# A change to a kernel

A Trainium2 kernel in Tile for eight cores. Each change is traced through the code before it is run; then its result is given, and at the end why.

## The inputs

From the reference program:

~~~python
kernel_name = 'mk_decoder_postln_d1_seqx_r4_d3e54d'
~~~

The reference program's inputs, by name, type and shape, before any split over the cores:

~~~text
x: bfloat16 [8, 256, 512]
ctx_2048: bfloat16 [8, 256, 512]
L0_attn_Wi: bfloat16 [512, 512]
L0_attn_Wf: bfloat16 [512, 512]
L0_attn_Wg: bfloat16 [512, 512]
L0_attn_w_norm: bfloat16 [512]
L0_attn_Wo: bfloat16 [512, 512]
L0_xattn_w: bfloat16 [512]
L0_xattn_u: bfloat16 [512]
L0_ffn_w_gate_up: bfloat16 [2816, 512]
L0_ffn_w_down: bfloat16 [512, 1408]
~~~

## The kernel

This version passes the check below.

~~~python
import concourse.bass as bass
import concourse.tile as tile
from concourse import mybir
BF = mybir.dt.bfloat16
FP16 = mybir.dt.float16
FP = mybir.dt.float32
ALU = mybir.AluOpType
ACT = mybir.ActivationFunctionType
AX = mybir.AxisListType
ALL = ("core_a", "core_b", "hbm")
NEG = -1.0e38
MAGIC = 1536.0
QMAX = 127.0
ORDER = """
spin xTp table0 wf0p xT wf1p wf0 wm0 pf10 wf1 pf00 wm1 wi0p wi1p wm2 wi0 pf01 s3 r3 pf11 wi1 wr1 wr0
wc1 pi00 wr2 wc0 gf0 pv m4 pi01 gf1 wd0 wg0p gi0 wc2 wd1 pm vT wg1p wg0 nw hB0 uw pi10 wd2 hA0 wg1
pi11 hs0 wcon pg00 gi1 pg01 m5a hB1 wo1p gg0 hc m5 wo0p hA1 wo10 xg0 pb pg10 wo01 wo11 sq0 hs1 pg11
wo00 ws0p gg1 va0 po0 s4 tv0 ws0 r4 rv0 xg1 sq1 table1 ws1p xp0 va1 cTp tv1 po1 a0bn rv1 ws1 a0ag
wr3 a0v a0nm a0pw xp1 cT x10 wc3 a1bn wd3 +5 pk0 a1ag kd0 a1v a1nm a1pw +2 ws2p os0 x11 ws2 +3 pk1
bc arrive d0 kd1 oc ea0 aa0 os1 ed0 A0 pB0 ra0 d1 qs0 ps0 ea1 rr0 aa1 ed1 pc qc den0 A1 rvv0 pB1 nu0
ld0 qs1 rd0 ra1 y0 ps1 +27 py0 b0bn rr1 b0ag b0v den1 b0pw b0nm rvv1 ld1 x20 nu1 rd1 am0 table2 y1
sx0 +14 py1 rx0 qx0 er0 qc0_ b1bn pq0 qT0 b1ag +2 G00 b1v b1nm b1pw U00 x21 sl00 G01 uc00 am1 h00
G02 sl01 sx1 rx1 U02 er1 qx1 hm00 sl02 G03 qc1_ h02 pq1 hm02 sl03 U03 qT1 U01 uc03 h03 G11 uc01 U11
h01 hm03 sl11 G10 uc11 hm01 h11 U10 m20 sl10 uh0 sh0 G12 rh0 rq02 rq01 rq00 h10 U12 sl12 cl02 cl01
hm10 ph01 uc12 cl00 G13 hm11 ev01 h12 ph00 sl13 ph02 ev00 U13 ev02 hm12 pd01 h13 hm13 pd00 m21 uh1
sh1 rh1 rq11 pd02 rq12 rq10 cl11 cl12 cl10 ph11 xf0 ph12 ev11 c0bn ev12 +2 pd11 c0ag c0v c0nm c0pw
ph10 o0 ev10 send0 +3 pd10 pd12 xf1 c1s2 c1nm c1t c1v c1pw o1 send1
"""
PLACE = """
spin@PE xTp@PE table0@ACT wf0p@PE xT@DVE wf1p@PE wf0@DVE wm0@DVE pf10@PE wf1@DVE pf00@PE wm1@DVE
wi0p@PE wi1p@PE wm2@DVE wi0@ACT pf01@PE s3@DVE r3@DVE pf11@PE wi1@ACT wr1@DVE wr0@POOL wc1@DVE
pi00@PE wr2@POOL wc0@DVE gf0@ACT pv@PE m4@DVE pi01@PE gf1@ACT wd0@POOL wg0p@PE gi0@ACT wc2@DVE
wd1@POOL pm@PE vT@DVE wg1p@PE wg0@ACT nw@DVE hB0@DVE uw@POOL pi10@PE wd2@POOL hA0@DVE wg1@ACT
pi11@PE hs0@DVE wcon@POOL pg00@PE gi1@ACT pg01@PE m5a@ACT hB1@DVE wo1p@PE gg0@ACT hc@DVE m5@DVE
wo0p@PE hA1@POOL wo10@ACT xg0@DVE pb@PE pg10@PE wo01@DVE wo11@ACT sq0@POOL hs1@DVE pg11@PE wo00@ACT
ws0p@PE gg1@ACT va0@PE po0@PE s4@DVE tv0@DVE ws0@ACT r4@DVE rv0@POOL xg1@DVE sq1@DVE table1@ACT
ws1p@PE xp0@DVE va1@PE cTp@PE tv1@DVE po1@PE a0bn@DVE rv1@POOL ws1@ACT a0ag@DVE wr3@ACT a0v@DVE
a0nm@DVE a0pw@POOL xp1@DVE cT@ACT x10@POOL wc3@DVE a1bn@DVE wd3@POOL pk0@PE a1ag@DVE kd0@ACT a1v@DVE
a1nm@DVE a1pw@POOL ws2p@PE os0@DVE x11@POOL ws2@ACT pk1@PE bc@POOL d0@DVE kd1@ACT oc@DVE ea0@DVE
aa0@ACT os1@DVE ed0@ACT A0@ACT pB0@DVE ra0@ACT d1@POOL qs0@DVE ps0@DVE ea1@ACT rr0@ACT aa1@DVE
ed1@ACT pc@DVE qc@DVE den0@DVE A1@ACT rvv0@DVE pB1@DVE nu0@POOL ld0@ACT qs1@DVE rd0@ACT ra1@ACT
y0@DVE ps1@DVE py0@PE b0bn@DVE rr1@ACT b0ag@DVE b0v@DVE den1@DVE b0pw@POOL b0nm@DVE rvv1@DVE ld1@ACT
x20@DVE nu1@POOL rd1@ACT am0@DVE table2@ACT y1@DVE sx0@DVE py1@PE rx0@DVE qx0@DVE er0@DVE qc0_@DVE
b1bn@DVE pq0@PE qT0@DVE b1ag@DVE G00@PE b1v@DVE b1nm@DVE b1pw@POOL U00@PE x21@DVE sl00@ACT G01@PE
uc00@ACT am1@DVE h00@POOL G02@PE sl01@ACT sx1@DVE rx1@DVE U02@PE er1@DVE qx1@POOL hm00@DVE sl02@ACT
G03@PE qc1_@DVE h02@DVE pq1@PE hm02@DVE sl03@ACT U03@PE qT1@DVE U01@PE uc03@ACT h03@POOL G11@PE
uc01@ACT U11@PE h01@POOL hm03@DVE sl11@ACT G10@PE uc11@ACT hm01@DVE h11@POOL U10@PE m20@DVE sl10@ACT
uh0@DVE sh0@DVE G12@PE rh0@DVE rq02@DVE rq01@ACT rq00@POOL h10@DVE U12@PE sl12@ACT cl02@POOL
cl01@DVE hm10@DVE ph01@PE uc12@ACT cl00@DVE G13@PE hm11@DVE ev01@ACT h12@POOL ph00@PE sl13@ACT
ph02@PE ev00@DVE U13@PE ev02@ACT hm12@DVE pd01@PE h13@DVE hm13@DVE pd00@PE m21@DVE uh1@DVE sh1@DVE
rh1@DVE rq11@DVE pd02@PE rq12@POOL rq10@ACT cl11@DVE cl12@DVE cl10@POOL ph11@PE xf0@DVE ph12@PE
ev11@ACT c0bn@DVE ev12@ACT pd11@PE c0ag@DVE c0v@DVE c0nm@DVE c0pw@POOL ph10@PE o0@DVE ev10@ACT
send0@POOL pd10@PE pd12@PE xf1@DVE c1s2@ACT c1nm@DVE c1t@DVE c1v@DVE c1pw@POOL o1@POOL send1@POOL
"""
STATS = {'a0': 'bn', 'a1': 'bn', 'b0': 'bn', 'b1': 'bn', 'c0': 'bn'}
def input_shard_spec():
    return {
        "x": (ALL, None, None),
        "ctx_2048": (ALL, None, None),
        "L0_ffn_w_gate_up": (ALL, None),
        "L0_ffn_w_down": (ALL, None),
    }
def kernel(tc, ins, outs):
    nc = tc.nc
    x, ctx = ins["x"], ins["ctx_2048"]
    wi, wf, wg, wo = (ins["L0_attn_" + n] for n in ("Wi", "Wf", "Wg", "Wo"))
    wn, ww, wu = ins["L0_attn_w_norm"], ins["L0_xattn_w"], ins["L0_xattn_u"]
    w1, w2 = ins["L0_ffn_w_gate_up"], ins["L0_ffn_w_down"]
    out = outs[0]
    V, S, G, T = nc.vector, nc.scalar, nc.gpsimd, nc.tensor
    with (
        tc.sbuf_pool(name="const", bufs=1) as cp,
        tc.psum_pool(name="pmm", bufs=5) as pmm,
        tc.psum_pool(name="ptp", bufs=2) as ptp,
        tc.psum_pool(name="psm", bufs=1) as psm,
        tc.sbuf_pool(name="work", bufs=2) as wp,
    ):
        def rows(w):
            return w.rearrange("(t p) d -> p t d", p=128)
        xt = cp.tile([128, 2, 512], BF, name="xt")
        raw = {n: cp.tile([128, 4, 512], BF, name="raw" + n) for n in "figo"}
        w1r = cp.tile([128, 3, 512], BF, name="w1r")
        w2r = cp.tile([128, 768], BF, name="w2r")
        ct_ = cp.tile([128, 2, 512], BF, name="ct_")
        vec = cp.tile([12, 128], BF, name="vec")
        A, B = nc.sync.dma_start, nc.scalar.dma_start
        def half(nm, w, h):
            return dict(out=raw[nm][:, 2 * h : 2 * h + 2, :], in_=rows(w[h * 256 : (h + 1) * 256, :]))
        A(out=xt[:], in_=rows(x[0]))
        B(**half("f", wf, 0))
        A(**half("f", wf, 1))
        B(out=w1r[:, 0:2, :], in_=rows(w1[0:256, :]))
        A(out=w1r[0:96, 2, :], in_=w1[256:352, :])
        B(**half("i", wi, 0))
        A(**half("i", wi, 1))
        B(**half("g", wg, 0))
        A(**half("g", wg, 1))
        for k, w in enumerate((wn, ww, wu)):
            A(out=vec[4 * k : 4 * k + 4, :], in_=w[:].rearrange("(t p) -> t p", p=128))
        A(out=w2r[0:64, :], in_=w2[:, 0:768])
        A(out=w2r[64:128, 0:640], in_=w2[:, 768:1408])
        A(out=raw["o"][:], in_=rows(wo[:, :]))
        A(out=ct_[:], in_=rows(ctx[0]))
        ops = {}
        class Op:
            pass
        ENGINE = dict(e.split("@") for e in PLACE.split())
        def op(name, eng, ns, deps, fn, take=None, free=(), at=0, two=1):
            o = Op()
            o.alts = dict(zip(eng.split("/"), ns if isinstance(ns, tuple) else (ns,)))
            o.eng = ENGINE.get(name, eng.split("/")[0])
            o.name, o.fn, o.take, o.free, o.at, o.two = name, fn, take, free, at, two
            o.deps = [d for d in deps if d]
            ops[name] = o
        t_ = {}
        def W2(name, tag, shape, dt):
            t_[name] = wp.tile(shape, dt, tag=tag, name=tag)
            return t_[name]
        def psum(pool, name, shape, dt):
            p = dict(mm=pmm, tp=ptp, sm=psm)[pool]
            t_[name] = p.tile(shape, dt, tag=name if pool == "sm" else pool, name=name)
            return t_[name]
        smt = psm.tile([128, 512], FP, name="smt")
        spun, va, pb = smt[:, 0:256], [smt[:, 256:257], smt[:, 272:273]], smt[:, 288:289]
        pv, pm = smt[:, 304:316], smt[0:1, 384:512]
        def evac(name, dst, src):
            (V.tensor_copy if ops[name].eng == "DVE" else S.copy)(dst, src)
        def affine(name, dst, src, scale, bias):
            e = ops[name].eng
            if e == "ACT":
                S.activation(dst, src, ACT.Copy, bias=bias, scale=scale)
            else:
                (V if e == "DVE" else G).tensor_scalar(dst, src, scale, bias, ALU.mult, ALU.add)
        def pair(name, dst, a, b, f):
            (V if ops[name].eng == "DVE" else G).tensor_tensor(dst, a, b, f)
        def clip(name, a):
            e = V if ops[name].eng == "DVE" else G
            e.tensor_scalar(a, a, MAGIC + QMAX, MAGIC - QMAX, ALU.min, ALU.max)
        def flat(a):
            return a.rearrange("p a b -> p (a b)")
        def tpose(dst_psum, src, idt):
            p = src.shape[0]
            T.transpose(dst_psum, src, idt[0:p, 0:p])
        def absmax(dst, src):
            V.tensor_reduce(dst, src, AX.X, ALU.max, apply_absolute_value=True)
        def ident(dt, name):
            i = cp.tile([128, 128], dt, name=name)
            G.memset(i[:], 1.0)
            G.affine_select(
                out=i[:], in_=i[:], compare_op=ALU.is_equal, fill=0.0,
                base=0, pattern=[[-1, 128]], channel_multiplier=1,
            )
            return i
        def const(shape, dt, name, value, eng=None):
            t = cp.tile(shape, dt, name=name)
            (eng or V).memset(t[:], value)
            return t
        warm = const([128, 256], BF, "warm", 0.0)
        idb = ident(BF, "idb")
        idh = ident(FP16, "idh")
        ones = const([128, 1], BF, "ones", 1.0)
        onesh = const([128, 1], FP16, "onesh", 1.0)
        one1 = const([1, 1], BF, "one1", 1.0)
        mhalf = const([128, 1], FP, "mhalf", -0.5)
        c40 = const([128, 1], FP, "c40", 40.0)
        m3 = const([128, 3], FP, "m3", 1.0)
        V.memset(w2r[64:128, 640:768], 0.0)
        s3, r3 = (cp.tile([128, 3], FP, name=n) for n in ("s3", "r3"))
        s4, r4 = (cp.tile([128, 1], FP, name=n) for n in ("s4", "r4"))
        wh = cp.tile([128, 3, 512], FP16, name="wh")
        wh2 = cp.tile([128, 768], FP16, name="wh2")
        m4 = cp.tile([128, 1], BF, name="m4")
        m5a = cp.tile([1, 128], BF, name="m5a")
        m5 = cp.tile([1, 2, 64], BF, name="m5")
        xT = cp.tile([128, 4, 256], BF, name="xT")
        cT = cp.tile([128, 4, 256], BF, name="cT")
        vT = cp.tile([128, 12], FP, name="vT")
        nw = cp.tile([128, 4], FP, name="nw")
        uw = cp.tile([128, 4], FP, name="uw")
        WT = {nm: cp.tile([128, 4, 512], BF, name="wT" + nm) for nm in "fig"}
        WT["o"] = cp.tile([128, 4, 512], FP16, name="wTo")
        wsend = cp.tile([128, 2112], BF, name="wsend")
        wrecv = cp.tile([128, 8, 2112], BF, name="wrecv")
        orecv = [cp.tile([128, 8, 512], BF, name=f"orecv{c}") for c in range(2)]
        W = 130
        def scan_tiles(nm, dt0, dt1, dto):
            d0 = [None] * 2
            d1 = [None] * 2
            o = [None] * 2
            for c in range(2):
                d0[c] = cp.tile([128, 4, W], dt0, name=f"{nm}d0{c}") if dt0 else None
                d1[c] = cp.tile([128, 4, W], dt1, name=f"{nm}d1{c}")
                o[c] = cp.tile([128, 4 * W + 4], dto, name=f"{nm}o{c}")
                if dt0:
                    G.memset(d0[c][:, :, 0:2], 0.0)
                G.memset(d1[c][:, :, 0:2], NEG if nm == "o" else 0.0)
            return d0, d1, o
        hA, hB, hO = scan_tiles("h", FP, FP, FP16)
        _, oB, oO = scan_tiles("o", None, FP, FP)
        pA, pB, pO = scan_tiles("p", FP, BF, BF)
        _, qB, qO = scan_tiles("q", None, BF, BF)
        wcon = cp.tile([128, 4, W], FP, name="wcon")
        G.memset(wcon[:, :, 0:1], NEG)
        G.memset(wcon[:, :, 1:2], 0.0)
        def cur(o):
            return o[:, 1 : 1 + 4 * W].rearrange("p (a b) -> p a b", a=4)[:, :, 2:W]
        def prev(o):
            return o[:, 2 : 2 + 4 * W].rearrange("p (a b) -> p a b", a=4)[:, :, 0:128]
        def last(o):
            return o[:, 1 : 1 + 4 * W].rearrange("p (a b) -> p a b", a=4)[:, :, W - 1 : W]
        def scan(o, a, b, init, op0, op1):
            V.tensor_tensor_scan(o[:, 1 : 1 + 4 * W], flat(a[:]), flat(b[:]), init, op0, op1)
        def data(t):
            return t[:, :, 2:W]
        def turn(name, dep, at, src, dst, eng, ns, cold):
            def tp():
                p = psum("tp", name + "p", [128, 4, 256], BF)
                for c in range(2):
                    for k in range(4):
                        tpose(p[:, k, c * 128 : (c + 1) * 128], src[:, c, k * 128 : (k + 1) * 128], idb)
            op(name + "p", "PE", 856 if cold else 530, dep, tp, take="tp", at=at)
            op(name, eng, ns, [name + "p"],
               lambda: evac(name, dst[:], t_[name + "p"][:]), free=(name + "p",))
        op("spin", "PE", 2135, [], lambda: spin(10), at=0)
        turn("xT", ["spin"], 2650, xt, xT, "DVE", 598, True)
        turn("cT", [], 11600, ct_, cT, "ACT/DVE", (904, 598), False)
        def spin(n, after=None):
            if after:
                a = t_[after][:]
                a = a[:, 0, 0:1] if len(a.shape) == 3 else a[:, 0:1]
                w = {FP: mhalf, BF: ones, FP16: onesh}[a.dtype]
                T.matmul(smt[0:1, 352:353], w[:], a, start=True, stop=True)
            for _ in range(int(n)):
                T.matmul(spun, warm[:, 0:128], warm[:], start=True, stop=True)
        def wtrans(nm, h, at, eng):
            key = f"w{nm}{h}"
            def tp():
                p = psum("tp", key + "p", [128, 4, 256], BF)
                for e in range(2):
                    for k in range(4):
                        tpose(
                            p[:, k, e * 128 : (e + 1) * 128],
                            raw[nm][:, 2 * h + e, k * 128 : (k + 1) * 128], idb,
                        )
            op(key + "p", "PE", 856 if key == "wf0" else 640 if key == "wf1" else 530, [], tp, take="tp", at=at)
            op(key, eng, (904, 598) if eng[0] == "A" else (598, 904), [key + "p"],
               lambda: evac(key, WT[nm][:, :, h * 256 : (h + 1) * 256], t_[key + "p"][:]),
               free=(key + "p",))
        for nm, h, at, eng in (
            ("f", 0, 3400, "ACT/DVE"), ("f", 1, 4200, "ACT/DVE"), ("i", 0, 6150, "ACT/DVE"),
            ("i", 1, 6900, "DVE/ACT"), ("g", 0, 7750, "DVE/ACT"), ("g", 1, 8550, "ACT/DVE"),
        ):
            wtrans(nm, h, at, eng)
        def vecs():
            T.matmul(pv, vec[:], idb[0:12, 0:12], start=True, stop=True)
        op("pv", "PE", 115, [], vecs, at=8800)
        op("vT", "DVE", 77, ["pv"], lambda: V.tensor_copy(vT[:], pv))
        op("nw", "DVE", 70, ["vT"], lambda: V.tensor_scalar(nw[:], vT[:, 0:4], -1.0, None, ALU.mult))
        def wcons():
            for k in range(4):
                G.tensor_copy(wcon[:, k, 2:W], vT[:, 4 + k : 5 + k].to_broadcast([128, 128]))
        def uws():
            G.tensor_tensor(uw[:], vT[:, 4:8], vT[:, 8:12], ALU.add)
            G.tensor_scalar(uw[:], uw[:], -1.0, 40.0, ALU.mult, ALU.add)
        op("wcon", "POOL", 920, ["vT"], wcons)
        op("uw", "POOL", 407, ["vT"], uws)
        def wo_tp(h):
            p = psum("tp", f"wo{h}p", [128, 2, 512], BF)
            for kk in range(2):
                for e in range(4):
                    k = 2 * h + kk
                    tpose(
                        p[:, kk, e * 128 : (e + 1) * 128],
                        raw["o"][:, e, k * 128 : (k + 1) * 128], idb,
                    )
        def wo_ev(name, h, kk):
            k = 2 * h + kk
            src, dst = t_[f"wo{h}p"][:, kk, :], WT["o"][:, k, :]
            if ops[name].eng == "DVE":
                V.tensor_scalar(dst, src, nw[:, k : k + 1], None, ALU.mult)
            else:
                S.activation(dst, src, ACT.Copy, scale=nw[:, k : k + 1])
        for h in range(2):
            op(f"wo{h}p", "PE", 530, [], lambda h=h: wo_tp(h), take="tp", at=10750)
            for kk, eng in enumerate(("DVE/ACT", "ACT/DVE")):
                op(f"wo{h}{kk}", eng, (571, 392) if kk else (392, 571), [f"wo{h}p", "nw"],
                   lambda h=h, kk=kk: wo_ev(f"wo{h}{kk}", h, kk), free=(f"wo{h}p",))
        row3 = (128, 128, 96)
        def w1_int(t):
            r = row3[t]
            affine(f"wr{t}", wh[0:r, t, :], w1r[0:r, t, :], r3[0:r, t : t + 1], MAGIC)
        def deq(name, dst, src, s):
            (V if ops[name].eng == "DVE" else G).tensor_scalar(dst, src, -MAGIC, s, ALU.add, ALU.mult)
        def w1_deq(t):
            r = row3[t]
            deq(f"wd{t}", w1r[0:r, t, :], wh[0:r, t, :], s3[0:r, t : t + 1])
        for t in range(3):
            op(f"wm{t}", "DVE", 602, [], lambda t=t: absmax(m3[0 : row3[t], t : t + 1], w1r[0 : row3[t], t, :]),
               at=(5050, 5050, 5350)[t])
            op(f"wr{t}", "ACT/DVE/POOL", (613, 263, 640), ["r3"], lambda t=t: w1_int(t))
            op(f"wc{t}", "DVE/POOL", (202, 1880), [f"wr{t}"], lambda t=t: clip(f"wc{t}", wh[0 : row3[t], t, :]))
            op(f"wd{t}", "POOL/DVE", (640, 263), [f"wc{t}"], lambda t=t: w1_deq(t))
        op("s3", "DVE", 70, ["wm0", "wm1", "wm2"],
           lambda: V.tensor_scalar(s3[:], m3[:], 1.0 / QMAX, 1e-8, ALU.mult, ALU.max))
        op("r3", "DVE", 88, ["s3"], lambda: V.reciprocal(r3[:], s3[:]))
        def w1_tp(h):
            p = psum("tp", f"ws{h}p", [128, 2, 352], BF)
            for kk in range(2):
                k = 2 * h + kk
                for rt in range(3):
                    tpose(
                        p[:, kk, rt * 128 : rt * 128 + row3[rt]],
                        w1r[0 : row3[rt], rt, k * 128 : (k + 1) * 128], idb,
                    )
        for h in range(2):
            op(f"ws{h}p", "PE", 330, ["wd0", "wd1", "wd2"], lambda h=h: w1_tp(h), take="tp")
            op(f"ws{h}", "ACT/DVE", (638, 436), [f"ws{h}p"],
               lambda h=h: evac(f"ws{h}", wsend[:, h * 704 : (h + 1) * 704], flat(t_[f"ws{h}p"][:])),
               free=(f"ws{h}p",))
        def w2_pm():
            T.matmul(pm, m4[:], idb[:], start=True, stop=True)
        def w2_m5():
            V.tensor_tensor(
                m5[:], m5a[:, 0:64].unsqueeze(1).to_broadcast([1, 2, 64]),
                m5a[:, 64:128].unsqueeze(1).to_broadcast([1, 2, 64]), ALU.max,
            )
        def w2_pb():
            T.matmul(pb, flat(m5[:]), one1[:], start=True, stop=True)
        def w2_tp():
            p = psum("tp", "ws2p", [128, 6, 128], BF)
            for j in range(6):
                tpose(p[:, j, :], w2r[:, j * 128 : (j + 1) * 128], idb)
        op("m4", "DVE", 869, [], lambda: absmax(m4[:], w2r[:]), at=9150)
        op("pm", "PE", 150, ["m4"], w2_pm)
        op("m5a", "ACT", 158, ["pm"], lambda: S.copy(m5a[:], pm))
        op("m5", "DVE", 135, ["m5a"], w2_m5)
        op("pb", "PE", 100, ["m5"], w2_pb)
        op("s4", "DVE", 65, ["pb"],
           lambda: V.tensor_scalar(s4[:], pb, 1.0 / QMAX, 1e-8, ALU.mult, ALU.max))
        op("r4", "DVE", 75, ["s4"], lambda: V.reciprocal(r4[:], s4[:]))
        op("wr3", "ACT/DVE/POOL", (827, 329, 900), ["r4"],
           lambda: affine("wr3", wh2[:], w2r[:], r4[:], MAGIC))
        op("wc3", "DVE/POOL", (269, 2600), ["wr3"], lambda: clip("wc3", wh2[:]))
        op("wd3", "POOL/DVE", (900, 329), ["wc3"], lambda: deq("wd3", w2r[:], wh2[:], s4[:]))
        op("ws2p", "PE", 330, ["wd3"], w2_tp, take="tp")
        op("ws2", "ACT/DVE", (638, 436), ["ws2p"],
           lambda: evac("ws2", wsend[:, 1408:2112], flat(t_["ws2p"][:])[:, 0:704]), free=("ws2p",))
        def bcast():
            cc.remote_dma_broadcast_einops(
                wrecv[:], wsend[:], remote_sem=cc.sems[0], repeat="R p f -> S p R f"
            )
            cc.wait_inc(cc.sems[0], 16, acquire=[wrecv[:]])
        op("bc", "POOL", 10, ["ws0", "ws1", "ws2"], bcast)
        def ln_ops(pre, src, dep, dst, name, eng, free=(), summed=True):
            g = lambda n: t_[pre + n][:]
            small = ("s2", "nm", "t", "v", "rs", "nb")
            made = {}
            def target():
                return made.setdefault(0, dst()) if not made else made[0]
            def junk():
                return flat(t_["sq" + pre[1]][:]) if pre[0] == "a" else target()
            def sq():
                for n in small:
                    W2(pre + n, "l" + n, [128, 1], FP)
                S.activation(junk(), src(), ACT.Square, accum_out=g("s2"))
            def total():
                W2(pre + "s1", "ls1", [128, 1], FP)
                S.activation(junk(), src(), ACT.Copy, accum_out=g("s1"))
            def bn():
                for n in small:
                    W2(pre + n, "l" + n, [128, 1], FP)
                V.bn_stats(W2(pre + "st", "lst", [128, 6], FP)[:], src())
            if STATS.get(pre) == "bn":
                op(pre + "bn", "DVE", 602, dep, bn)
                op(pre + "ag", "DVE", 75, [pre + "bn"],
                   lambda: V.bn_aggr(W2(pre + "mv", "lmv", [128, 2], FP)[:], g("st")))
                op(pre + "v", "DVE", 69, [pre + "ag"],
                   lambda: V.tensor_scalar(g("v"), g("mv")[:, 1:2], 1e-5, None, ALU.add))
                op(pre + "nm", "DVE", 69, [pre + "ag"],
                   lambda: V.tensor_scalar(g("nm"), g("mv")[:, 0:1], -1.0, None, ALU.mult))
            else:
                if not summed:
                    op(pre + "s1", "ACT", 613, dep, total)
                    dep = [pre + "s1"]
                op(pre + "s2", "ACT", 613, dep, sq)
                op(pre + "nm", "DVE", 69, dep + [pre + "s2"],
                   lambda: V.tensor_scalar(g("nm"), g("s1"), -1.0 / 512, None, ALU.mult))
                op(pre + "t", "DVE", 69, [pre + "s2"],
                   lambda: V.tensor_scalar(g("t"), g("s2"), 1.0 / 512, 1e-5, ALU.mult, ALU.add))
                op(pre + "v", "DVE", 130, [pre + "t", pre + "nm"],
                   lambda: V.scalar_tensor_tensor(g("v"), g("nm"), g("nm"), g("t"), ALU.mult,
                                                  ALU.subtract, reverse1=True))
            op(pre + "pw", "POOL", 505, [pre + "v"],
               lambda: G.tensor_tensor(g("rs"), g("v"), mhalf[:], ALU.pow))
            def apply():
                if ops[name].eng != "ACT":
                    e = V if ops[name].eng == "DVE" else G
                    e.tensor_scalar(target(), src(), g("nm"), g("rs"), ALU.add, ALU.mult)
                else:
                    S.activation(target(), src(), ACT.Identity, bias=g("nb"), scale=g("rs"))
            to_act = ENGINE.get(name, eng) == "ACT"
            if to_act:
                op(pre + "nb", "DVE", 70, [pre + "pw"],
                   lambda: V.tensor_tensor(g("nb"), g("nm"), g("rs"), ALU.mult))
            op(name, "DVE/ACT" if free else "DVE/ACT/POOL", (720, 664) if free else (456, 706, 660),
               [pre + "nm"] + [pre + "nb" if to_act else pre + "pw"], apply, free=free)
            if name not in ENGINE:
                ops[name].eng = eng
        def proj(c, nm, h):
            key = f"p{nm}{c}"
            if h == 0:
                psum("mm", key + "0", [128, 4, 128], FP)
            for e in (2 * h, 2 * h + 1):
                for k in range(4):
                    T.matmul(
                        t_[key + "0"][:, e, :], WT[nm][:, k, e * 128 : (e + 1) * 128],
                        xT[:, k, c * 128 : (c + 1) * 128],
                        start=(k == 0), stop=(k == 3),
                    )
        def gate(c, nm):
            src = t_[f"p{nm}{c}0"][:]
            if nm == "f":
                S.activation(data(hA[c]), src, ACT.Tanh, scale=0.5)
            elif nm == "i":
                S.activation(data(hB[c]), src, ACT.Silu)
            else:
                S.activation(W2(f"sg{c}", "sg", [128, 4, 128], FP16)[:], src, ACT.Silu)
        def hgrn(c):
            for nm in "fig":
                for h in range(2):
                    op(f"p{nm}{c}{h}", "PE", 530, ["xT", f"w{nm}{h}", f"p{nm}{c}0" if h else None],
                       lambda nm=nm, h=h: proj(c, nm, h), take=None if h else "mm")
                op(f"g{nm}{c}", "ACT", 478, [f"p{nm}{c}1", "table0"], lambda nm=nm: gate(c, nm),
                   free=(f"p{nm}{c}0",))
            op(f"hB{c}", "DVE", 602, [f"gf{c}", f"gi{c}"],
               lambda: V.scalar_tensor_tensor(
                   data(hB[c]), data(hA[c]), 1.0, data(hB[c]), ALU.subtract, ALU.mult))
            op(f"hA{c}", "DVE/POOL/ACT", (335, 577, 520), [f"hB{c}"],
               lambda: affine(f"hA{c}", data(hA[c]), data(hA[c]), 0.5, 0.5))
            if c:
                op("hc", "DVE", 71, ["hs0"], lambda: V.tensor_copy(hB[1][:, :, 1:2], last(hO[0])))
            op(f"hs{c}", "DVE", 1132, [f"hA{c}", f"hB{c}", "hc" if c else None],
               lambda: scan(hO[c], hA[c], hB[c], 0.0, ALU.mult, ALU.add))
            def xg():
                pair(f"xg{c}", W2(f"xg{c}", "xg", [128, 4, 128], FP16)[:], cur(hO[c]), t_[f"sg{c}"][:], ALU.mult)
            op(f"xg{c}", "DVE/POOL", (335, 1110), [f"hs{c}", f"gg{c}"], xg)
            def sq():
                d, a = W2(f"sq{c}", "sq", [128, 4, 128], BF)[:], t_[f"xg{c}"][:]
                if ops[f"sq{c}"].eng == "ACT":
                    S.square(d, a)
                else:
                    pair(f"sq{c}", d, a, a, ALU.mult)
            op(f"sq{c}", "ACT/DVE/POOL", (520, 335, 1110), [f"xg{c}"], sq)
            def po():
                p = psum("mm", f"po{c}", [128, 512], FP)
                for e in range(4):
                    T.matmul(p[:], t_[f"xg{c}"][:, e, :], WT["o"][:, e, :], start=(e == 0), stop=(e == 3))
            def pvar():
                for e in range(4):
                    T.matmul(va[c], t_[f"sq{c}"][:, e, :], ones[:], start=(e == 0), stop=(e == 3))
            def tv():
                V.tensor_scalar(W2(f"tv{c}", "tv", [128, 1], FP)[:], va[c], 1.0 / 512, 4e-5, ALU.mult, ALU.add)
            def rv():
                G.tensor_tensor(W2(f"rv{c}", "rv", [128, 1], FP)[:], t_[f"tv{c}"][:], mhalf[:], ALU.pow)
            def xp():
                V.scalar_tensor_tensor(
                    W2(f"xp{c}", "xp", [128, 512], FP)[:], t_[f"po{c}"][:], t_[f"rv{c}"][:], xt[:, c, :],
                    ALU.mult, ALU.add, accum_out=W2(f"a{c}s1", "ls1", [128, 1], FP)[:])
            op(f"po{c}", "PE", 1060, [f"xg{c}"] + [f"wo{h}{k}" for h in range(2) for k in range(2)], po, take="mm")
            op(f"va{c}", "PE", 80, [f"sq{c}"], pvar)
            op(f"tv{c}", "DVE", 65, [f"va{c}"], tv)
            op(f"rv{c}", "POOL", 505, [f"tv{c}"], rv)
            op(f"xp{c}", "DVE", 663, [f"po{c}", f"rv{c}"], xp, free=(f"po{c}",))
            def dst():
                return W2(f"x1{c}", "x1", [128, 512], FP16)[:]
            ln_ops(f"a{c}", lambda: t_[f"xp{c}"][:], [f"xp{c}"], dst, f"x1{c}", "DVE")
        def wkv(c):
            F4 = [128, 4, 128]
            def pk():
                p = psum("tp", f"pk{c}", F4, FP16)
                for k in range(4):
                    tpose(p[:, k, :], t_[f"x1{c}"][:, k * 128 : (k + 1) * 128], idh)
            op(f"pk{c}", "PE", 260, [f"x1{c}"], pk, take="tp")
            op(f"kd{c}", "ACT/DVE", (478, 598), [f"pk{c}"], lambda: evac(f"kd{c}", data(oB[c]), t_[f"pk{c}"][:]), free=(f"pk{c}",))
            if c:
                for n, b, o in (("o", oB, oO), ("q", qB, qO), ("p", pB, pO)):
                    op(n + "c", "DVE", 71, [n + "s0"], lambda b=b, o=o: V.tensor_copy(b[1][:, :, 1:2], last(o[0])))
            op(f"os{c}", "DVE", 1132, [f"kd{c}", "wcon", "oc" if c else None],
               lambda: scan(oO[c], oB[c], wcon, NEG, ALU.max, ALU.add))
            op(f"d{c}", "DVE/POOL", (602, 1110), [f"os{c}"],
               lambda: pair(f"d{c}", W2(f"d{c}", "d", F4, FP)[:], data(oB[c]), prev(oO[c]), ALU.subtract))
            def ea():
                e = W2(f"ea{c}", "ea", F4, FP)[:]
                if ops[f"ea{c}"].eng == "DVE":
                    V.tensor_scalar(e, t_[f"d{c}"][:], 0.0, None, ALU.min)
                else:
                    S.activation(e, t_[f"d{c}"][:], ACT.Relu, scale=-1.0)
            def aa():
                a = W2(f"aa{c}", "aa", F4, FP)[:]
                if ops[f"aa{c}"].eng == "DVE":
                    V.tensor_scalar(a, t_[f"d{c}"][:], 0.0, None, ALU.max)
                else:
                    S.activation(a, t_[f"d{c}"][:], ACT.Relu)
            op(f"ea{c}", "DVE/ACT", (335, 520), [f"d{c}"], ea)
            op(f"aa{c}", "ACT/DVE", (520, 335), [f"d{c}"], aa)
            def ra():
                r = W2(f"ra{c}", "ra", F4, FP)
                for k in range(4):
                    S.activation(r[:, k, :], t_[f"d{c}"][:, k, :], ACT.Relu, bias=uw[:, k : k + 1], scale=-1.0)
            op(f"ra{c}", "ACT", 1626, [f"d{c}", "uw"], ra)
            op(f"ed{c}", "ACT", 520, [f"ea{c}", "table1"],
               lambda: S.activation(data(qB[c]), t_[f"ea{c}"][:], ACT.Exp,
                                    scale=1.0 if ops[f"ea{c}"].eng == "DVE" else -1.0))
            op(f"A{c}", "ACT", 520, [f"aa{c}", "table1"],
               lambda: S.activation(data(pA[c]), t_[f"aa{c}"][:], ACT.Exp, scale=-1.0))
            op(f"rr{c}", "ACT", 613, [f"ra{c}", "table1"],
               lambda: S.activation(W2(f"rr{c}", "rr", F4, BF)[:], t_[f"ra{c}"][:], ACT.Exp, bias=c40[:], scale=-1.0))
            vv = cT[:, :, c * 128 : (c + 1) * 128]
            op(f"pB{c}", "DVE/POOL", (335, 1110), [f"ed{c}", "cT"],
               lambda: pair(f"pB{c}", data(pB[c]), data(qB[c]), vv, ALU.mult))
            op(f"qs{c}", "DVE", 1132, [f"A{c}", f"ed{c}", "qc" if c else None],
               lambda: scan(qO[c], pA[c], qB[c], 0.0, ALU.mult, ALU.add))
            op(f"ps{c}", "DVE", 1132, [f"A{c}", f"pB{c}", "pc" if c else None],
               lambda: scan(pO[c], pA[c], pB[c], 0.0, ALU.mult, ALU.add))
            op(f"den{c}", "DVE/POOL", (335, 1110), [f"qs{c}", f"rr{c}"],
               lambda: pair(f"den{c}", W2(f"den{c}", "den", F4, BF)[:], prev(qO[c]), t_[f"rr{c}"][:], ALU.add))
            op(f"ld{c}", "ACT", 520, [f"den{c}", "table1"],
               lambda: S.activation(t_[f"ra{c}"][:], t_[f"den{c}"][:], ACT.Ln))
            op(f"rd{c}", "ACT", 520, [f"ld{c}", "table1"],
               lambda: S.activation(t_[f"den{c}"][:], t_[f"ra{c}"][:], ACT.Exp, scale=-1.0))
            op(f"rvv{c}", "POOL/DVE", (1110, 335), [f"rr{c}", "cT"],
               lambda: pair(f"rvv{c}", W2(f"nu{c}", "nu", F4, BF)[:], t_[f"rr{c}"][:], vv, ALU.mult))
            op(f"nu{c}", "DVE/POOL", (335, 1110), [f"ps{c}", f"rvv{c}"],
               lambda: pair(f"nu{c}", t_[f"nu{c}"][:], prev(pO[c]), t_[f"nu{c}"][:], ALU.add))
            op(f"y{c}", "DVE/POOL", (335, 1110), [f"nu{c}", f"rd{c}"],
               lambda: pair(f"y{c}", t_[f"nu{c}"][:], t_[f"nu{c}"][:], t_[f"den{c}"][:], ALU.mult))
            def py():
                p = psum("mm", f"py{c}", [128, 512], FP)
                T.matmul(p[:], idh[:], t_[f"x1{c}"][:], start=True, stop=False)
                for k in range(4):
                    T.matmul(
                        p[:, k * 128 : (k + 1) * 128], t_[f"nu{c}"][:, k, :], idb[:],
                        start=False, stop=(k == 3),
                    )
            op(f"py{c}", "PE", 600, [f"y{c}"], py, take="mm")
            def dst():
                return W2(f"x2{c}", "x2", [128, 512], FP)[:]
            ln_ops(f"b{c}", lambda: t_[f"py{c}"][:], [f"py{c}"], dst, f"x2{c}", "ACT",
                   free=(f"py{c}",), summed=False)
        def w2col(k):
            return 1408 + 128 * (k % 6) + 64 * (k // 6)
        PARTS = ((0, 4), (4, 8), (8, 11))
        def ffn(c):
            g = lambda n: t_[n + str(c)]
            def am():
                for n in ("m", "sx", "rx", "er", "m2", "uh", "rh", "sh"):
                    W2(n + str(c), n, [128, 1], FP)
                W2(f"hm{c}", "hm", [128, 4], FP)
                absmax(g("m")[:], g("x2")[:])
            op(f"am{c}", "DVE", 602, [f"x2{c}"], am)
            op(f"sx{c}", "DVE", 69, [f"am{c}"],
               lambda: V.tensor_scalar(g("sx")[:], g("m")[:], 1.0 / QMAX, 1e-8, ALU.mult, ALU.max))
            op(f"rx{c}", "DVE", 75, [f"sx{c}"], lambda: V.reciprocal(g("rx")[:], g("sx")[:]))
            op(f"er{c}", "DVE", 69, [f"rx{c}"],
               lambda: V.tensor_scalar(g("er")[:], g("rx")[:], 1e-8, None, ALU.mult))
            op(f"qx{c}", "ACT/DVE/POOL", (613, 396, 660), [f"rx{c}"],
               lambda: affine(f"qx{c}", W2(f"qx{c}", "qx", [128, 512], FP16)[:], g("x2")[:], g("rx")[:], MAGIC))
            op(f"qc{c}_", "DVE/POOL", (202, 1880), [f"qx{c}"], lambda: clip(f"qc{c}_", g("qx")[:]))
            def pq():
                p = psum("tp", f"pq{c}", [128, 4, 128], FP16)
                for k in range(4):
                    tpose(p[:, k, :], g("qx")[:, k * 128 : (k + 1) * 128], idh)
            op(f"pq{c}", "PE", 260, [f"qc{c}_"], pq, take="tp")
            def unbias(name, dst, src):
                if ops[name].eng == "DVE":
                    V.tensor_scalar(dst, src, -MAGIC, None, ALU.add)
                else:
                    S.activation(dst, src, ACT.Copy, bias=-MAGIC)
            op(f"qT{c}", "DVE/ACT", (331, 478), [f"pq{c}"],
               lambda: unbias(f"qT{c}", W2(f"qT{c}", "sq", [128, 4, 128], BF)[:], g("pq")[:]),
               free=(f"pq{c}",))
            def up(j, nm, r):
                if nm == "G":
                    psum("mm", f"U{c}{j}", [128, 352], FP)
                    psum("mm", f"G{c}{j}", [128, 352], FP)
                p = t_[f"{nm}{c}{j}"]
                for k in range(4):
                    T.matmul(
                        p[:], g("qT")[:, k, :], wrecv[:, r, k * 352 : (k + 1) * 352],
                        start=(k == 0), stop=(k == 3),
                    )
            def sl(j):
                S.activation(W2(f"sl{c}{j}", "sl", [128, 352], FP)[:], t_[f"G{c}{j}"][:], ACT.Silu, scale=g("sx")[:])
            def hh(j):
                if f"h{c}" not in t_:
                    W2(f"h{c}", "h", [128, 1408], FP)
                u = t_[("uc" if by_pool(j) else "U") + f"{c}{j}"]
                pair(f"h{c}{j}", g("h")[:, j * 352 : (j + 1) * 352], t_[f"sl{c}{j}"][:], u[:], ALU.mult)
            def by_pool(j):
                return ENGINE.get(f"h{c}{j}") == "POOL"
            def uc(j):
                S.copy(W2(f"uc{c}{j}", "uc", [128, 352], FP)[:], t_[f"U{c}{j}"][:])
            for j in range(4):
                op(f"G{c}{j}", "PE", 700, [f"qT{c}", "arrive"], lambda j=j: up(j, "G", j), take="mm", two=2)
                op(f"U{c}{j}", "PE", 700, [f"qT{c}", "arrive", f"G{c}{j}"], lambda j=j: up(j, "U", 4 + j))
                op(f"sl{c}{j}", "ACT", 438, [f"G{c}{j}", "table2"], lambda j=j: sl(j), take="sl", free=(f"G{c}{j}",))
                if by_pool(j):
                    op(f"uc{c}{j}", "ACT", 344, [f"U{c}{j}"], lambda j=j: uc(j), take="uc", free=(f"U{c}{j}",))
                op(f"h{c}{j}", "DVE/POOL", (435, 790), [f"sl{c}{j}", (f"uc{c}{j}" if by_pool(j) else f"U{c}{j}")],
                   lambda j=j: hh(j), free=(f"uc{c}{j}" if by_pool(j) else f"U{c}{j}", f"sl{c}{j}"))
                op(f"hm{c}{j}", "DVE", 435, [f"h{c}{j}"],
                   lambda j=j: absmax(g("hm")[:, j : j + 1], g("h")[:, j * 352 : (j + 1) * 352]))
            op(f"m2{c}", "DVE", 73, [f"hm{c}{j}" for j in range(4)],
               lambda: V.tensor_reduce(g("m2")[:], g("hm")[:], AX.X, ALU.max))
            op(f"uh{c}", "DVE", 130, [f"m2{c}", f"er{c}"],
               lambda: V.tensor_scalar(g("uh")[:], g("m2")[:], 1.0 / QMAX, g("er")[:], ALU.mult, ALU.max))
            op(f"rh{c}", "DVE", 75, [f"uh{c}"], lambda: V.reciprocal(g("rh")[:], g("uh")[:]))
            op(f"sh{c}", "DVE", 130, [f"uh{c}"],
               lambda: V.tensor_scalar(g("sh")[:], g("uh")[:], g("sx")[:], None, ALU.mult))
            def rounded(n):
                lo, hi = PARTS[n]
                q = W2(f"qh{c}{n}", f"qh{n}", [128, (hi - lo) * 128], FP16)[:]
                src = g("h")[:, lo * 128 : hi * 128]
                affine(f"rq{c}{n}", q, src, g("rh")[:], MAGIC)
            def ph(n):
                lo, hi = PARTS[n]
                p = psum("tp", f"ph{c}{n}", [128, hi - lo, 128], FP16)
                for k in range(hi - lo):
                    tpose(p[:, k, :], t_[f"qh{c}{n}"][:, k * 128 : (k + 1) * 128], idh)
            def ev(n):
                lo, hi = PARTS[n]
                d = W2(f"hT{c}{n}", f"hT{n}", [128, hi - lo, 128], BF)[:]
                unbias(f"ev{c}{n}", d, t_[f"ph{c}{n}"][:])
            def pd(n):
                lo, hi = PARTS[n]
                if n == 1:
                    psum("mm", f"pd{c}1", [128, 512], FP)
                for k in range(lo, hi):
                    T.matmul(
                        t_[f"pd{c}1"][:].rearrange("p (r o) -> p r o", r=8), t_[f"hT{c}{n}"][:, k - lo, :],
                        wrecv[:, :, w2col(k) : w2col(k) + 64],
                        start=(k == 4), stop=(k == 10),
                    )
            for n in range(3):
                k = (512, 512, 384)[n]
                op(f"rq{c}{n}", "ACT/DVE/POOL", (186 + k * 5 // 6, 130 + k * 25 // 48, 130 + k * 52 // 50), [f"rh{c}"], lambda n=n: rounded(n))
                op(f"cl{c}{n}", "DVE/POOL", (69 + k * 25 // 96, 100 + k * 7 // 2), [f"rq{c}{n}"],
                   lambda n=n: clip(f"cl{c}{n}", t_[f"qh{c}{n}"][:]))
                op(f"ph{c}{n}", "PE", 260, [f"cl{c}{n}"], lambda n=n: ph(n), take="tp")
                op(f"ev{c}{n}", "DVE/ACT", (64 + k * 25 // 48, 51 + k * 5 // 6), [f"ph{c}{n}"],
                   lambda n=n: ev(n), free=(f"ph{c}{n}",))
            op(f"pd{c}1", "PE", 1060, [f"ev{c}1", "arrive"], lambda: pd(1), take="mm")
            op(f"pd{c}0", "PE", 1060, [f"ev{c}0", f"pd{c}1"], lambda: pd(0))
            op(f"pd{c}2", "PE", 790, [f"ev{c}2", f"pd{c}0"], lambda: pd(2))
            op(f"xf{c}", "DVE", 663, [f"pd{c}2", f"sh{c}"],
               lambda: V.scalar_tensor_tensor(
                   W2(f"xf{c}", "xp", [128, 512], FP)[:], t_[f"pd{c}1"][:], g("sh")[:], g("x2")[:],
                   ALU.mult, ALU.add, accum_out=W2(f"c{c}s1", "ls1", [128, 1], FP)[:]), free=(f"pd{c}1",))
            def dst():
                return W2(f"o{c}", "o", [128, 512], BF)[:]
            ln_ops(f"c{c}", lambda: t_[f"xf{c}"][:], [f"xf{c}"], dst, f"o{c}", "DVE")
            def gather():
                cc.remote_dma_broadcast_einops(
                    orecv[c][:], t_[f"o{c}"][:], remote_sem=cc.sems[1 + c], repeat="R p f -> S p R f"
                )
                cc.wait_inc(cc.sems[1 + c], 16, acquire=[orecv[c][:]])
                nc.sync.dma_start(
                    out=out[:, c * 128 : (c + 1) * 128, :].rearrange("b p d -> p b d"),
                    in_=orecv[c][:],
                )
            op(f"send{c}", "POOL", 10, [f"o{c}"], gather)
        op("table0", "ACT", 1283, [], lambda: S.preload_act_table_set("silu_and_others"), at=2892)
        hgrn(0)
        hgrn(1)
        op("table1", "ACT", 1283, [f"g{n}{c}" for n in "fig" for c in range(2)],
           lambda: S.preload_act_table_set("natural_log_exp_and_others"))
        wkv(0)
        wkv(1)
        op("table2", "ACT", 1283, ["rd0", "rd1"], lambda: S.preload_act_table_set("silu_and_others"))
        op("arrive", "ARR", 13400, ["bc"], lambda: None)
        ffn(0)
        ffn(1)
        order = ORDER.split()
        with tc.collective(
            replica_groups=[list(range(8))],
            shared_outs=[wrecv[:], orecv[0][:], orecv[1][:]], sems=3,
        ) as cc:
            with tc.manual_schedule(engines={
                mybir.EngineType.PE, mybir.EngineType.Activation, mybir.EngineType.DVE,
                mybir.EngineType.Pool,
            }):
                for n in order:
                    if n[0] == "+":
                        spin(*n[1:].split("@"))
                    else:
                        ops[n].fn()
~~~

## The check

Each version is built for the chip and then run in the instruction-level simulator with its race detector on. The run must end, and the outputs must be finite and agree with the reference within bounds. A version can fail by a data race, a semaphore race, a deadlock, NaN or inf, wrong values, a read of memory that it has not written, or a refusal by the build. The simulator fills memory that was never written with NaN and refuses most reads of bytes that still belong to an earlier tile. Tile gives a tile its slot at its first write; tiles of one tag take their slots in the order in which the code first writes them, while other ready work may be reordered; a deadlock over slots is found when the kernel is built.

## Change 1, to the kernel above

~~~diff
--- before.py
+++ after.py
@@ -1,6 +1,7 @@
 import concourse.bass as bass
 import concourse.tile as tile
 from concourse import mybir
+from concourse.libnrt import PhysicalAddress, get_dma_mask_from_physical, logical_to_physical_core_id
 BF = mybir.dt.bfloat16
 FP16 = mybir.dt.float16
 FP = mybir.dt.float32
@@ -660,10 +661,18 @@
                 return W2(f"o{c}", "o", [128, 512], BF)[:]
             ln_ops(f"c{c}", lambda: t_[f"xf{c}"][:], [f"xf{c}"], dst, f"o{c}", "DVE")
             def gather():
-                cc.remote_dma_broadcast_einops(
-                    orecv[c][:], t_[f"o{c}"][:], remote_sem=cc.sems[1 + c], repeat="R p f -> S p R f"
-                )
-                cc.wait_inc(cc.sems[1 + c], 16, acquire=[orecv[c][:]])
+                sem = cc.sems[1 + c]
+                for arm in tc.SwitchCoreId([mybir.EngineType.Pool]):
+                    rank = arm.logical % 8
+                    phys = [logical_to_physical_core_id(arm.logical - rank + r, arm.node_id_4) for r in range(8)]
+                    to = PhysicalAddress.from_phys(phys[0])
+                    masks = [get_dma_mask_from_physical(p, phys[0]) for p in phys]
+                    cc.remote_dma(
+                        orecv[c][:, rank, :], t_[f"o{c}"][:], remote_sem=sem,
+                        pid=to.pnc, routing_id=to.rid, dma_engine_mask=masks[rank],
+                    )
+                    if rank == 0:
+                        cc.wait_inc(sem, sum(m.bit_count() for m in masks), acquire=[orecv[c][:]])
                 nc.sync.dma_start(
                     out=out[:, c * 128 : (c + 1) * 128, :].rearrange("b p d -> p b d"),
                     in_=orecv[c][:],
~~~

### Trace

1. Hunks, in order.
 - Import hunk: adds `PhysicalAddress`, `get_dma_mask_from_physical` and `logical_to_physical_core_id`. No buffer is touched.
 - `gather()` hunk: removes `remote_dma_broadcast_einops` into `orecv[c][:]` and the wait of 16 that every core ran on `cc.sems[1 + c]`. It adds a Pool-only switch over core ids, one `remote_dma` per arm from `o{c}` to `orecv[c][:, rank, :]` at `phys[0]`, and a `wait_inc` in the rank 0 arm alone.
 - Left as context: `nc.sync.dma_start(out=out[:, c * 128 : (c + 1) * 128, :]..., in_=orecv[c][:])`, after the `for arm` loop.

2. Imports and names. The three imported names are used only in `gather`. The result of `get_dma_mask_from_physical` is an integer, since `m.bit_count()` is called on it. `rank`, `phys`, `to` and `masks` are set within one arm before use. `sem` is set before the loop and `c` is the argument of `ffn`, so no late binding arises: `ffn(0)` and `ffn(1)` each have their own `c`. The interfaces of these helpers are not printed.

3. Shapes of the new transfer. `orecv[c]` is `[128, 8, 512]` BF, so `orecv[c][:, rank, :]` is `[128, 512]` BF: 1024 bytes per partition at byte `rank * 1024`. `o{c}` is `W2(f"o{c}", "o", [128, 512], BF)`, also 1024 bytes. Rank 0 fills bytes 0 to 1023, rank 3 fills 3072 to 4095, rank 7 fills 7168 to 8191. The eight slices are disjoint and cover the 8192 bytes of the tile. Dim 0 is the partition dim with 128 rows on both sides, and the dtypes are equal, so no cast is asked for. This place closes on its arithmetic.

4. Who is the destination? `arm.logical - rank + r` with `rank = arm.logical % 8` gives the eight members of the group. For logical 0 the list is 0..7; for logical 3, 3-3+r = 0..7; for logical 7, 0..7 again. `to = PhysicalAddress.from_phys(phys[0])`, and `pid=to.pnc, routing_id=to.rid` name that core in every arm. So core 3 writes core 0's slice 3, core 7 writes core 0's slice 7, and core 0 writes its own slice 0. No line of `gather` sends to a core of rank 1 to 7.

5. Semaphore count on rank 0. Each sender uses `dma_engine_mask=masks[rank]`, where `masks` is computed from the same `phys` in every arm. The wait is for `sum(m.bit_count() for m in masks)`. If a send posts one increment per engine in its mask, as the Trainium skill's DMA page describes for engines that finish independently, the sum is exactly the full count of all eight senders. The old constant was 16 for eight senders of a broadcast, two each; with two bits per mask the new sum is also 16. The print does not show the mask widths, but the sum follows them. Could a partial count meet the wait? The wait asks for the whole total, so a missing increment from any sender keeps it closed. The two chunks use `sems[1]` and `sems[2]`, with `sems[0]` for `bc`, so no semaphore is shared between transfers.

6. Source side. `o0` and `o1` are two tiles of tag `"o"` in a pool with `bufs=2`, so chunk 1 does not reuse chunk 0's slot. `send{c}` follows `o{c}` in `ORDER`, and the read of `t_[f"o{c}"][:]` in each arm is an ordinary traced read of that tile. Nothing writes either tile afterwards. A hang from the sends is not seen: ranks 1 to 7 no longer wait for anything on these semaphores.

7. Rank 0, by hand. The Pool arm sends slice 0, then waits for the total with `acquire=[orecv[c][:]]`; afterwards the sync DMA reads the eight filled slices into rows `c*128..c*128+127` for all eight batches. The wait runs on Pool and the copy on sync, and Tile orders the copy after the acquire, which is the access of `orecv[c]` in that arm. For c=0 and c=1 core 0's output is complete and right.

8. Rank 3 and rank 7, by hand. Is any byte of their own `orecv[c]` written before the copy? The tile is made by `cp.tile([128, 8, 512], BF, name=f"orecv{c}")`; no memset touches it, in contrast to the scan tiles. The only former writer was the broadcast, which put all eight slices on every core, and it is removed. The new `remote_dma` in their arm targets `phys[0]`, not themselves, and even `orecv[c][:, 3, :]` on core 3 stays unwritten. The condition `if rank == 0:` skips their wait.

9. Do ranks 1 to 7 run the output copy? `SwitchCoreId([mybir.EngineType.Pool])` covers Pool only, and the `nc.sync.dma_start` is dedented out of the loop, so every core executes it. On core 3 it moves 128 x 8192 bytes of never written SBUF into `out`, once for each chunk. The simulator's fill makes these bytes NaN, so the whole `out` of seven cores is NaN. A race is not the name for it, as no writer exists there.

10. Could that be harmless? It would be if only core 0's `out` were compared; `input_shard_spec` names inputs only, and no printed line limits the output to one core. In the code before the change every core wrote a full `out`. The check says the outputs must be finite, and it also objects to reading memory not written.

11. Weighing. Shapes, slices, semaphore totals and source lifetime close. The fault certain on every schedule is the copy of unwritten `orecv[c]` on ranks 1 to 7. A DMA carries the fill on to the output, so NaN in `out` is the likeliest form, with a refused read of unwritten memory second. What remains open is whether only core 0's output counts, in which case the version would pass. The forecast is NaN in an output.

Verdict before the run: it produces NaN or inf (chance of passing: 33 in 100).

### Result

The version read memory that it had not written, or went out of bounds.

~~~text
concourse.bass_interp.WorkerFailure: Worker process crashed during simulation: 2 (exit code 1), 3 (exit code 1), 4 (exit code 1), 5 (exit code 1), 6 (exit code 1), 7 (exit code 1), 8 (exit code 1)
Worker 2 raised RuntimeError: Attempt to read data for sbuf tensor orecv0_176 (id: 44) accessed memory that's uninitialized
(The other workers' errors are in this exception's `raised`, and on stderr.)
~~~

## Why change 1 failed

Another version passed the same check. Against the failing version:

~~~diff
--- before.py
+++ after.py
@@ -662,7 +662,7 @@
             ln_ops(f"c{c}", lambda: t_[f"xf{c}"][:], [f"xf{c}"], dst, f"o{c}", "DVE")
             def gather():
                 sem = cc.sems[1 + c]
-                for arm in tc.SwitchCoreId([mybir.EngineType.Pool]):
+                for arm in tc.SwitchCoreId([mybir.EngineType.Pool, mybir.EngineType.SP]):
                     rank = arm.logical % 8
                     phys = [logical_to_physical_core_id(arm.logical - rank + r, arm.node_id_4) for r in range(8)]
                     to = PhysicalAddress.from_phys(phys[0])
@@ -673,10 +673,10 @@
                     )
                     if rank == 0:
                         cc.wait_inc(sem, sum(m.bit_count() for m in masks), acquire=[orecv[c][:]])
-                nc.sync.dma_start(
-                    out=out[:, c * 128 : (c + 1) * 128, :].rearrange("b p d -> p b d"),
-                    in_=orecv[c][:],
-                )
+                        nc.sync.dma_start(
+                            out=out[:, c * 128 : (c + 1) * 128, :].rearrange("b p d -> p b d"),
+                            in_=orecv[c][:],
+                        )
             op(f"send{c}", "POOL", 10, [f"o{c}"], gather)
         op("table0", "ACT", 1283, [], lambda: S.preload_act_table_set("silu_and_others"), at=2892)
         hgrn(0)
~~~

Every send goes to `phys[0]`, through `pid=to.pnc, routing_id=to.rid`. Only core 0's `orecv[c]` is therefore filled, one slice per sender. The broadcast that used to write all eight slices on every core is removed, and no memset touches the tile. The `nc.sync.dma_start(... in_=orecv[c][:])` after the loop still runs on every core.

On ranks 1 to 7 it reads an `orecv[0]` that nothing wrote. The message names `orecv0_176` on worker 2; workers 2 to 8 are seven, likely ranks 1 to 7.

No wait helps there. `wait_inc` declares a gain; a read after the join waits for the largest count over the arms, and the join pads the other arms up to it. The count is met without any data. The deciding rule, that unwritten bytes may as a rule not be read, comes from the check and the message.

The second hunk moves the copy under `if rank == 0:`; the first adds `mybir.EngineType.SP`, so the SP copy can stand in an arm. The unwritten read is cured, not silenced, though seven cores now leave `out` unwritten, which the check accepts.

On a chip (not run) the copy would move leftover SBUF bytes to seven cores' `out`; whether anything uses those is not printed.

The trace in hindsight. Steps 4, 8 and 9 decided it and reached the cause, but the form foreseen was wrong. Step 9, "makes these bytes NaN, so the whole `out` of seven cores is NaN": the simulator refused the read itself; step 11 put that form second. Step 10, "It would be if only core 0's `out` were compared", and step 11, "in which case the version would pass": the refusal needs no comparison, and the passing version writes `out` on rank 0 alone. Step 7, "The wait runs on Pool": here `wait_inc` holds no engine; the SP copy's read carries the wait. Step 6, "no longer wait for anything", and step 8, "skips their wait": the copy after the join waits for a padded count. The mask widths in step 5 were left open.

To carry over. When a broadcast to every core becomes sends to one core, check that each remaining read of the receive buffer runs only on that core; a count padded at a join brings no data.
